# A change to a kernel

A Trainium2 kernel in raw Bass. Each change is traced through the code before it is run; then its result is given, and at the end why.

## The inputs

From the reference program:

~~~python
kernel_name = 'mk_flamingo_gated_d2_seqx_r4_2f54d1'
~~~

The reference program's inputs, by name, type and shape:

~~~text
x: float32 [8, 256, 512]
ctx_2048: float32 [8, 256, 512]
mask_Bx1xSxS_fk0: float32 [8, 1, 256, 256]
g_xattn: float32 [2]
g_ffn: float32 [2]
L0_ffn_gate_w: float32 [64, 512]
L0_ffn_w_gate: float32 [64, 352, 512]
L0_ffn_w_up: float32 [64, 352, 512]
L0_ffn_w_down: float32 [64, 512, 352]
L0_ffn_sh_gate: float32 [704, 512]
L0_ffn_sh_up: float32 [704, 512]
L0_ffn_sh_down: float32 [512, 704]
L1_xattn_Wq: float32 [512, 512]
L1_xattn_Wk: float32 [512, 512]
L1_xattn_Wv: float32 [512, 512]
L1_xattn_Wo: float32 [512, 512]
L1_xattn_gate: float32 [1, 32, 1, 1]
L1_ffn_router_weight: float32 [8, 512]
L1_ffn_router_bias: float32 [8]
L1_ffn_gate_up_proj: float32 [8, 512, 1024]
L1_ffn_gate_up_proj_bias: float32 [8, 1024]
L1_ffn_down_proj: float32 [8, 512, 512]
L1_ffn_down_proj_bias: float32 [8, 512]
~~~

## The kernel

This version passes the check below. Parts that the changes do not touch are left out, as marked.

~~~python
import concourse.bass as bass
from concourse import mybir
from contextlib import ExitStack
F32 = mybir.dt.float32
U32 = mybir.dt.uint32
F32R = mybir.dt.float32r
ALU = mybir.AluOpType
ACT = mybir.ActivationFunctionType
AX = mybir.AxisListType
ds = bass.ds
P = 128
B, S, D = 8, 256, 512
T = B * S
TT = T // P
ST = S // P
# ... lines 16 to 19 left out
CT = CAP // P
# ... lines 21 to 27 left out
NTOK = 512
NH, HD = 32, 16
E1, I1, K1 = 8, 512, 2
JT = 3
JC = JT * P
# ... lines 33 to 108 left out
def layer0_attention(nc, t, d):
    scale = D ** -0.5
    with ExitStack() as ctx:
        ph = Phase(nc, ctx, "a_")
        cn = [ph.sb(f"cn{p}", [P, ST, D]) for p in range(2)]
        ct = [ph.sb(f"ct{p}", [P, DC, S]) for p in range(2)]
        cts = [ph.sb(f"cts{p}", [P, DC, S]) for p in range(2)]
# ... lines 116 to 190 left out
        def _(pe):
            pe.sem_inc(x_added, ST)
            with pe.Fori(0, B // 2) as j:
                for p in range(2):
# ... lines 195 to 197 left out
                    for e in range(DC):
                        for s in range(ST):
                            mm = pe.matmul(score[e][:, :], cn[p][:, s, e * P:(e + 1) * P], q[p][:, s, :], start=(s == 0), stop=(s == ST - 1))
                        mm.then_inc(score_ready, 1)
                    for s in range(ST):
                        pe.wait_ge(x_added, ST * b + s + 1)
                        for e in range(DC):
                            if s == 0:
                                pe.wait_ge(ctx_scaled, DC * b + e + 1)
                            mm = pe.matmul(out[s][:, :], cts[p][:, e, s * P:(s + 1) * P], prob[p][:, e, :], start=(e == 0), stop=(e == DC - 1))
                        mm.then_inc(out_ready, 1)
def transposed_tile(pe, psum, src, t):
    for c in range(DC):
        mm = pe.transpose(psum[:, c * P:(c + 1) * P], src[:, c * P:(c + 1) * P], t.ident[:, :])
    return mm
# ... lines 213 to 230 left out
def route_and_share(nc, t, d):
    W = E0 + 2
    NF = len(FTS)
    NS = NTOK // P
    with ExitStack() as ctx:
# ... lines 236 to 311 left out
        def _(act):
            def copy_tile(i, p):
# ... lines 314 to 316 left out
                act.activation(xts[p][:, :], tp[p][:, :], ACT.Copy).then_inc(xts_ready, 1)
            def copy_logits(i, p):
                act.wait_ge(logit_ready, 2 + i + 1)
                act.activation(row(logit, i), lg[p][:, 0:E0], ACT.Copy).then_inc(logit_out, 1)
# ... lines 321 to 426 left out
        def _(pe):
            pe.sem_inc(tp_ready, 2)
            pe.sem_inc(logit_ready, 2)
            def turn(i, p, first=False):
                pe.wait_ge(xn_ready, i + 1)
                if not first:
                    pe.wait_ge(xts_ready, i - 1)
                transposed_tile(pe, tp[p], xns[p], t).then_inc(tp_ready, 1)
            def logits(i, p, first=False):
# ... lines 436 to 438 left out
                for c in range(DC):
                    mm = pe.matmul(lg[p][:, 0:E0], xts[p][:, c * P:(c + 1) * P], gate_wt[:, c, :], start=(c == 0), stop=(c == DC - 1))
                mm.then_inc(logit_ready, 1)
            pe.wait_ge(router_in, 32)
            turn(0, 0, first=True)
            for i in range(2):
                turn(i + 1, 1 - i, first=(i == 0))
                logits(i, i, first=True)
            with pe.Fori(1, TT // 2 - 1) as j:
                for p in range(2):
                    turn(2 * j + p + 1, 1 - p)
                    logits(2 * j + p, p)
            turn(TT - 1, 1)
            logits(TT - 2, 0)
            logits(TT - 1, 1)
            def up(n, k):
                f, m = FTS[k]
                pe.wait_ge(h_ready, n * NF + k + 1)
                for w, psum, done in ((wg, pg, gate_done), (wu, pu, up_done)):
                    for c in range(DC):
                        mm = pe.matmul(psum[k % 2][0:m, :], w[:, c, f:f + m], t.xt[:, c, ds(n * NTOK, NTOK)], start=(c == 0), stop=(c == DC - 1))
                    mm.then_inc(done, 1)
            def down(n):
                pe.wait_ge(h_ready, n * NF + NF + 2)
                for s in range(NS):
                    pe.wait_ge(x_added, n * NS + s + 1)
                    for k, (f, m) in enumerate(FTS):
                        mm = pe.matmul(po[s % 2][:, :], h[0:m, k, s * P:(s + 1) * P], wd[0:m, k, :], start=(k == 0), stop=(k == NF - 1))
                    mm.then_inc(out_done, 1)
# ... lines 468 to 473 left out
            for i in range(0, TT, TT // 2):
                pe.matmul(count[:, i:i + TT // 2, :], t.before[:, :], chosen[:, i:i + TT // 2, :], start=True, stop=False)
                mm = pe.matmul(count[:, i:i + TT // 2, :], t.ones[:, :], chosen_before[:, i:i + TT // 2, :], start=False, stop=True)
            mm.then_inc(counted, 1)
# ... lines 478 to 485 left out
def experts(nc, t, d):
    with ExitStack() as ctx:
        ph = Phase(nc, ctx, "e_")
        NF = len(FT0)
# ... lines 490 to 536 left out
        def _(act):
            def copy_rows(e, p):
                def body(n):
                    for s in range(n):
                        u = CT * e + s
                        act.wait_ge(tp_ready, 2 * CT + u + 1)
                        act.activation(xt[p][:, :, s * P:(s + 1) * P], tp[(CT * p + s) % 2][:, :].rearrange("p (c s) -> p c s", c=DC),
                                       ACT.Copy).then_inc(xt_ready, rest(n, s))
# ... lines 545 to 597 left out
        def _(pe):
# ... lines 599 to 607 left out
            def up(j, e, p):
                def body(n):
                    pe.wait_ge(weights_in[p], 16 * (2 + NF) * (j + 1))
                    pe.wait_ge(xt_ready, 2 + CT * (e + 1))
                    for k, (f, m) in enumerate(FT0):
# ... lines 613 to 615 left out
                        for c in range(DC):
                            mm = pe.matmul(pg[q][0:m, 0:n * P], wg[p][:, c, f:f + m], xt[p][:, c, 0:n * P], start=(c == 0), stop=(c == DC - 1))
                        mm.then_inc(gate_done, 1)
                        for c in range(DC):
                            mm = pe.matmul(pu[q][0:m, 0:n * P], wu[p][:, c, f:f + m], xt[p][:, c, 0:n * P], start=(c == 0), stop=(c == DC - 1))
                        mm.then_inc(up_done, 1)
                by_load(pe, e, body)
            def down(e, p):
                def body(n):
                    pe.wait_ge(h_ready, 2 + NF * (e + 1))
                    for s in range(n):
                        pe.wait_ge(eo_ready, CT * e + s + 1)
                        for k, (f, m) in enumerate(FT0):
                            mm = pe.matmul(po[(CT * p + s) % 2][:, :], h[p][0:m, k, s * P:(s + 1) * P], wd[p][0:m, k, :], start=(k == 0), stop=(k == NF - 1))
                        mm.then_inc(out_done, rest(n, s))
# ... lines 631 to 676 left out
                    i = 2 * j + p
                    dve.wait_ge(gathered[p], 16 * choices * (j + 1))
                    for k in range(choices):
                        xs = row(t.x, i)
                        w = t.weight[:, ds(i, 1), k:k + 1].rearrange("p o k -> p (o k)")
                        dve.scalar_tensor_tensor(out=xs, in0=y[p][:, k, :], scalar=w, in1=xs, op0=ALU.mult, op1=ALU.add).then_inc(y_used, 1)
                        dve.wait_ge(y_used, 2 * choices + choices * i + k + 1)
def layer0(nc, t, d):
    with ExitStack() as ctx:
        ph = Phase(nc, ctx, "m_")
        t.addr = ph.sb("addr", [P, TT, 8])
        t.weight = ph.sb("weight", [P, TT, K0])
        t.load = ph.sb("load", [P, E0], U32)
        with ExitStack() as inner:
            ph = Phase(nc, inner, "z_")
            t.zero = ph.sb("zero", [P, ZROWS * D])
            t.zeroed, = ph.sems("zeroed")
            layer0_attention(nc, t, d)
            route_and_share(nc, t, d)
        experts(nc, t, d)
        combine(nc, t, d, "c_", K0)
def layer1_attention(nc, t, d):
    NU = ST * NH // 2
    NM = NH // 8
    NG = NH // 4
    NP = 4
    LT = 3
    NR = 3 * NM * 4 // 2
    KT = 2 * ST
    SWAP = [i ^ (HD // 2) for i in range(32)]
    with ExitStack() as ctx:
        ph = Phase(nc, ctx, "q_")
        stats6 = ph.sb("stats6", [P, TT, 6])
        wq = ph.sb("wq", [P, DC, D])
        wk = ph.sb("wk", [P, DC, D])
        wv = ph.sb("wv", [P, DC, D])
        wo = ph.sb("wo", [P, NG, D])
        rope = ph.sb("rope", [P, 2, S])
        rep = ph.sb("rep", [P, 2, 2, 4, P], F32R)
        head_gate = ph.sb("head_gate", [P, NH // 2, 4])
        mask = ph.sb("mask", [P, ST, S])
        cxt = ph.sb("cxt", [P, DC, S])
        qs = ph.sb("qs", [P, NH // 2, S], F32R)
        ks = ph.sb("ks", [P, NH // 2, 2 * S], F32R)
        vv = ph.sb("vv", [P, KT, NH, HD])
        masked = ph.sb("masked", [P, 2, 2, S])
        xns = masked[:, :, :, :].rearrange("p a k s -> p a (k s)")
        top = ph.sb("top", [P, 4])
        ntop = [ph.sb(f"ntop{p}", [P, 4]) for p in range(2)]
        total = [ph.sb(f"total{p}", [P, 4]) for p in range(2)]
        share = [ph.sb(f"share{p}", [P, 4]) for p in range(2)]
        norm = [ph.sb(f"norm{p}", [P, 4]) for p in range(2)]
        prob = [ph.sb(f"prob{p}", [P, 2, 2 * S]) for p in range(NP)]
        probt, probt_at = [], []
        for p in range(2):
            probt_at.append(nc.sbuf_base)
            probt.append(ph.sb(f"probt{p}", [P, 4, KT, S]))
        turned, straight = ([x[:, k, :, :] for x in probt] for k in range(2))
        part_bytes = NM * S * 4
        high, low = ([nc.alloc_sbuf_tensor_at(f"q_{name}{p}", [P, NM, S], F32R, offset=probt_at[p] + k * part_bytes) for p in range(2)]
                     for name, k in (("high", 2), ("low", 3)))
        ots = ph.sb("ots", [P, NG, S])
        xt = prob[0][:, :, :].rearrange("p a (c s) -> p (a c) s", s=S)
        score = [ph.ps(f"score{p}", [P, 2, D]) for p in range(2)]
        tps = ph.ps("tps", [P, 2, D])
        ot = [ph.ps(f"ot{p}", [P, D]) for p in range(2)]
        ring = [tps[:, 0, :], tps[:, 1, :], ot[0][:, :], ot[1][:, :]]
        weights_in, ctx_in, mask_in, gates_ready, stats_ready, rstd_ready, xn_ready, xtp_ready, xt_ready = ph.sems(
            "weights_in ctx_in mask_in gates_ready stats_ready rstd_ready xn_ready xtp_ready xt_ready")
        q_done, k_done, ak_done, v_done, av_done, q_turned, k_turned, q_split, k_split, ak_high, ak_split, v_ready = ph.sems(
            "q_done k_done ak_done v_done av_done q_turned k_turned q_split k_split ak_high ak_split v_ready")
        rep_in, rep_ready, stack_done, stacked_act, stacked_dve = ph.sems("rep_in rep_ready stack_done stacked_act stacked_dve")
        score_ready, mask_used, top_ready, exp_ready, norm_ready, prob_ready, tps_ready, probt0_ready, probt1_ready, value_done = ph.sems(
            "score_ready mask_used top_ready exp_ready norm_ready prob_ready tps_ready probt0_ready probt1_ready value_done")
        ot_copied, out_ready, x_added, dve_step, pool_step, norm_seen, dve_seen = ph.sems("ot_copied out_ready x_added dve_step pool_step norm_seen dve_seen")
        block = ctx.enter_context(nc.Block())
        def stack_tiles(c):
            kind, m, a = c // 8, c // 4 % 2 * 2, c % 4
            dst = (qs[:, :, :], ks[:, :, 0:S], ks[:, :, S:2 * S])[kind]
            return kind, m, a, dst[:, 4 * m + a:4 * m + a + 5:4, :]
# ... lines 757 to 762 stand in the diff
                sp.dma_start(w[:, :, :], d[n].rearrange("(c p) n -> p c n", p=P)).then_inc(weights_in, 16)
            sp.dma_start(wo[:, :, :], d["wo"]).then_inc(weights_in, 16)
            sp.dma_start(rope[:, :, :], d["rope"]).then_inc(weights_in, 16)
            sp.dma_start(probt[0][:, 0:2, :, :].rearrange("p a k s -> p (a k s)"), d["rep"]).then_inc(rep_in, 16)
            sp.dma_start(head_gate[:, :, :], d["head_gate"]).then_inc(weights_in, 16)
            def load(b):
                sp.dma_start(cxt[:, :, :], d["ctx_t"][ds(b, 1), :, :].rearrange("o (c p) s -> p (o c) s", p=P)).then_inc(ctx_in, 16)
            def load_mask(b):
                sp.dma_start(mask[:, :, :], d["mask"][ds(b, 1), :, :].rearrange("o (t p) k -> p (o t) k", p=P)).then_inc(mask_in, 16)
            load(0)
            load_mask(0)
            with sp.Fori(1, B) as b:
                sp.wait_ge(av_done, b)
                load(b)
                sp.wait_ge(mask_used, b)
                load_mask(b)
        @block.gpsimd
        def _(pool):
            pool.wait_ge(stats_ready, 1)
            row_rstd(pool, Serial(pool, pool_step, 0, 2), t)
            pool.sem_inc(rstd_ready, 1)
            with pool.Fori(0, B) as b:
                for u in range(NU):
                    pool.wait_ge(norm_ready, b * NU + u + 1)
                    pool.sem_inc(norm_seen, 1)
                    for k in range(4):
                        half = prob[u % NP][:, k % 2, (k // 2) * S:(k // 2 + 1) * S]
                        pool.tensor_scalar(half, half, norm[u % 2][:, k:k + 1], 1.0, ALU.mult, ALU.mult).then_inc(prob_ready, 1)
        @block.scalar
        def _(act):
            act.wait_ge(weights_in, 6 * 16)
            act.activation(head_gate[:, :, 2:4], head_gate[:, :, 2:4], ACT.Tanh).then_inc(gates_ready, 1)
            def prologue(b):
                for s in range(ST):
                    act.wait_ge(xtp_ready, ST * b + s + 1)
                    act.activation(xt[:, :, s * P:(s + 1) * P], score[1][:, s, :].rearrange("p (c s) -> p c s", c=DC), ACT.Copy).then_inc(xt_ready, 1)
            prologue(0)
            def batch(b, last=False):
                def stack(c):
                    act.wait_ge(stack_done, NR * b + c + 1)
                    act.activation(stack_tiles(c)[3], ring[c % 4].rearrange("p (t s) -> p t s", s=S), ACT.Copy).then_inc(stacked_act, 1)
                def values(k):
                    act.activation(vv[:, k, :, :], score[1 - k // ST][:, k % ST, :].rearrange("p (h d) -> p h d", d=HD), ACT.Copy).then_inc(v_ready, 1)
                for c in range(0, 8, 2):
                    stack(c)
                act.wait_ge(ak_done, b + 1)
                act.wait_ge(stack_done, NR * b + 8)
                act.activation(high[0][:, :, :], score[0][:, :, :].rearrange("p a (m s) -> p (a m) s", s=S), ACT.Copy).then_inc(ak_high, 1)
                act.wait_ge(v_done, b + 1)
                for k in range(ST):
                    values(k)
                for c in range(8, 16, 2):
                    stack(c)
                act.wait_ge(av_done, b + 1)
                for k in range(ST, KT):
                    values(k)
                for c in range(16, NR, 2):
                    stack(c)
                for i in range(NU + LT + 2):
                    if i == NU + LT - 1:
                        if not last:
                            prologue(b + 1)
                    v = i - LT
                    if 0 <= v < NU:
                        act.wait_ge(tps_ready, b * NU + v + 1)
                        g, s, pr, pair = unit(v)
                        if g >= 2 and v % 4 == 0:
                            act.wait_ge(value_done, b * NG + g - 1)
                        act.activation(probt[g % 2][:, 2 * pr + 1, :, s * P:(s + 1) * P], tps[:, 1, :].rearrange("p (n q) -> p n q", q=P), ACT.Copy).then_inc(probt1_ready, 1)
                    if i < NU:
                        act.wait_ge(top_ready, b * NU + i + 1)
                        if i >= NP:
                            act.wait_ge(tps_ready, b * NU + i - NP + 1)
                        for k in range(4):
# ... lines 837 to 846 stand in the diff
        @block.vector
        def _(dve):
            row_stats(dve, Serial(dve, dve_step, 0, ROW_STATS), t, stats6)
            dve.sem_inc(stats_ready, 1)
            dve.wait_ge(gates_ready, 1)
            step = Serial(dve, dve_step, ROW_STATS, 1)
            step(dve.memset(head_gate[:, :, 0:2], 1.0))
            dve.wait_ge(rep_in, 16)
            dve.tensor_copy(rep[:, :, :, :, :].rearrange("p a b c q -> p (a b c q)"), probt[0][:, 0:2, :, :].rearrange("p a k s -> p (a k s)")).then_inc(rep_ready, 1)
            dve.wait_ge(rep_ready, 1)
            dve.wait_ge(rstd_ready, 1)
            steps = 2 * 4 + 4 * NU
            def normalise(b):
                for s in range(ST):
                    dve.tensor_scalar(xns[:, s, :], row(t.x, ST * b + s), t.mv_at(ST * b + s, 0), t.rstd_at(ST * b + s),
                                      ALU.subtract, ALU.mult).then_inc(xn_ready, 1)
            def rotary(b, step):
                for n, done, raw_read, split in ((0, q_done, q_turned, q_split), (1, k_done, k_turned, k_split)):
                    dve.wait_ge(done, b + 1)
                    raw = score[n][:, :, :].rearrange("p a (m s) -> p (a m) s", s=S)
                    cos = rope[:, 0, :].unsqueeze(1).to_broadcast([P, NM, S])
                    sin = rope[:, 1, :].unsqueeze(1).to_broadcast([P, NM, S])
                    dve.sem_inc(dve_seen, 1)
                    step(dve.stream_shuffle(turned[n].rearrange("p m s -> p (m s)"), score[n][:, :, :].rearrange("p a f -> p (a f)"), SWAP))
                    dve.tensor_tensor(straight[n], raw, cos, ALU.mult).then_inc(raw_read, 1)
                    step(dve.tensor_tensor(turned[n], turned[n], sin, ALU.mult))
                    step(dve.tensor_tensor(straight[n], straight[n], turned[n], ALU.add))
                    step(dve.tensor_copy(high[n][:, :, :], straight[n]))
                    dve.tensor_tensor(low[n][:, :, :], straight[n], high[n][:, :, :].bitcast(F32), ALU.subtract).then_inc(split, 1)
            normalise(0)
            step = Serial(dve, dve_step, ROW_STATS + 1, 8)
            rotary(0, step)
            step.close()
            def batch(b, last=False):
                step = Serial(dve, dve_step, ROW_STATS + 1 + 8 + b * steps, steps)
                def stack(c):
                    dve.wait_ge(stack_done, NR * b + c + 1)
                    dve.tensor_copy(stack_tiles(c)[3], ring[c % 4].rearrange("p (t s) -> p t s", s=S)).then_inc(stacked_dve, 1)
                for c in range(1, 8, 2):
                    stack(c)
                dve.wait_ge(ak_high, b + 1)
                dve.tensor_tensor(low[0][:, :, :], score[0][:, :, :].rearrange("p a (m s) -> p (a m) s", s=S), high[0][:, :, :].bitcast(F32), ALU.subtract).then_inc(ak_split, 1)
                for c in range(9, NR, 2):
                    stack(c)
                dve.wait_ge(mask_in, 16 * (b + 1))
                step(dve.tensor_scalar(mask[:, :, :], mask[:, :, :], FMIN, None, ALU.max))
                for i in range(NU + LT):
                    if i < NU:
                        g, s, pr, pair = unit(i)
                        dve.wait_ge(score_ready, b * NU + i + 1)
                        if i >= 2:
                            dve.wait_ge(exp_ready, 4 * (b * NU + i - 1))
                        dve.sem_inc(dve_seen, 1)
                        for k in range(2):
                            ins = dve.tensor_tensor_reduce(out=masked[:, i % 2, k, :], in0=score[i % 2][:, k, 0:S], in1=mask[:, s, :], scale=1.0,
                                                           scalar=FMIN, op0=ALU.add, op1=ALU.max, accum_out=top[:, k:k + 1])
                            if i == NU - 1 and k == 1:
                                ins.then_inc(mask_used, 1)
                            else:
                                step.later(ins)
                        step.later(dve.reduce_max(top[:, 2:4], score[i % 2][:, :, S:2 * S], axis=AX.X))
                        step.all()
                        if i == NU - 1:
                            dve.wait_ge(mask_used, b + 1)
                        dve.tensor_scalar(ntop[i % 2][:, :], top[:, :], -1.0, None, ALU.mult).then_inc(top_ready, 1)
                        dve.wait_ge(top_ready, b * NU + i + 1)
                    v = i - 1
                    if 0 <= v < NU:
                        g, s, pr, pair = unit(v)
                        if v >= 2:
                            dve.wait_ge(prob_ready, 4 * (b * NU + v - 1))
                        dve.wait_ge(exp_ready, 4 * (b * NU + v + 1))
                        step(dve.reciprocal(share[v % 2][:, :], total[v % 2][:, :]))
                        dve.tensor_tensor(norm[v % 2][:, :], share[v % 2][:, :], head_gate[:, pair, :], ALU.mult).then_inc(norm_ready, 1)
                    if v == NU - 1:
                        if not last:
                            normalise(b + 1)
                    v = i - LT
                    if 0 <= v < NU:
                        dve.wait_ge(tps_ready, b * NU + v + 1)
                        g, s, pr, pair = unit(v)
                        if g >= 2 and v % 4 == 0:
                            dve.wait_ge(value_done, b * NG + g - 1)
                        dve.tensor_copy(probt[g % 2][:, 2 * pr, :, s * P:(s + 1) * P], tps[:, 0, :].rearrange("p (n q) -> p n q", q=P)).then_inc(probt0_ready, 1)
                if not last:
                    rotary(b + 1, step)
                for s in range(ST):
                    dve.wait_ge(out_ready, ST * b + s + 1)
                    xs = row(t.x, ST * b + s)
                    dve.scalar_tensor_tensor(out=xs, in0=tps[:, s, :], scalar=t.gates[:, 2:3], in1=xs, op0=ALU.mult, op1=ALU.add).then_inc(x_added, 1)
                if last:
                    step.steps = 4 * NU
                step.close()
            with dve.Fori(0, B - 1) as b:
                batch(b)
            batch(B - 1, last=True)
        @block.tensor
        def _(pe):
            pe.wait_ge(weights_in, 6 * 16)
            def heads_by_position(psum, w, x):
                for m in range(NM):
                    for c in range(DC):
                        mm = pe.matmul(psum[:, m // 2, (m % 2) * S:(m % 2 + 1) * S], w[:, c, m * P:(m + 1) * P], x[:, c, :], start=(c == 0), stop=(c == DC - 1))
                return mm
            def positions_by_head(psum, w, x):
                for s in range(ST):
                    for c in range(DC):
                        mm = pe.matmul(psum[:, s, :], x[:, c, s * P:(s + 1) * P], w[:, c, :], start=(c == 0), stop=(c == DC - 1))
                return mm
            def turn(b):
                for s in range(ST):
                    pe.wait_ge(xn_ready, ST * b + s + 1)
                    transposed_tile(pe, score[1][:, s, :], xns[:, s, :], t).then_inc(xtp_ready, 1)
            def q_product(b):
                pe.wait_ge(xt_ready, ST * b + ST)
                heads_by_position(score[0], wq, xt).then_inc(q_done, 1)
            pe.sem_inc(x_added, ST)
            turn(0)
            q_product(0)
            heads_by_position(score[1], wk, xt).then_inc(k_done, 1)
            def batch(b, last=False):
                def stack(kind):
                    for c in range(8 * kind, 8 * kind + 8):
                        if c >= 4:
                            pe.wait_ge((stacked_act, stacked_dve)[c % 2], NR // 2 * b + c // 2 - 1)
                        _, m, a, _ = stack_tiles(c)
                        n = kind % 2
                        pe.matmul(ring[c % 4], rep[:, min(kind, 1), 0, a, :], high[n][:, m:m + 2, :].rearrange("p m s -> p (m s)"), start=True, stop=False)
                        pe.matmul(ring[c % 4], rep[:, min(kind, 1), 1, a, :], low[n][:, m:m + 2, :].rearrange("p m s -> p (m s)"), start=False, stop=True).then_inc(stack_done, 1)
                pe.wait_ge(q_turned, b + 1)
                pe.wait_ge(ctx_in, 16 * (b + 1))
                heads_by_position(score[0], wk, cxt).then_inc(ak_done, 1)
                pe.wait_ge(q_split, b + 1)
                pe.wait_ge(x_added, ST * (b + 1))
                stack(0)
                pe.wait_ge(k_turned, b + 1)
                positions_by_head(score[1], wv, xt).then_inc(v_done, 1)
                pe.wait_ge(k_split, b + 1)
                stack(1)
                pe.wait_ge(ak_split, b + 1)
                positions_by_head(score[0], wv, cxt).then_inc(av_done, 1)
                stack(2)
                pe.wait_ge(stacked_act, NR // 2 * (b + 1))
                pe.wait_ge(stacked_dve, NR // 2 * (b + 1))
                pe.wait_ge(v_ready, KT * (b + 1))
                for i in range(NU + LT + 1):
                    if i < NU:
                        g, s, pr, pair = unit(i)
                        if i >= 2:
                            pe.wait_ge(exp_ready, 4 * (b * NU + i - 1))
                        for k in range(2):
                            mm = pe.matmul(score[i % 2][:, k, :], qs[64 * k:64 * k + 64, pair, s * P:(s + 1) * P], ks[64 * k:64 * k + 64, pair, :], start=True, stop=True)
                        mm.then_inc(score_ready, 1)
                    if i == NU + LT - 1:
                        if not last:
                            turn(b + 1)
                    v = i - LT
                    if 0 <= v < NU:
                        pe.wait_ge(prob_ready, 4 * (b * NU + v + 1))
                        if v >= 1:
                            pe.wait_ge(probt0_ready, b * NU + v)
                            pe.wait_ge(probt1_ready, b * NU + v)
                        for k in range(2):
                            mm = transposed_tile(pe, tps[:, k, :], prob[v % NP][:, k, :], t)
                        mm.then_inc(tps_ready, 1)
# ... lines 1012 to 1028 stand in the diff
                for s in range(ST):
                    for g in range(NG):
                        mm = pe.matmul(tps[:, s, :], ots[:, g, s * P:(s + 1) * P], wo[:, g, :], start=(g == 0), stop=(g == NG - 1))
                    mm.then_inc(out_ready, 1)
            with pe.Fori(0, B - 1) as b:
                batch(b)
            batch(B - 1, last=True)
def moe1(nc, t, d):
    with ExitStack() as ctx:
        ph = Phase(nc, ctx, "v_")
        t.addr = ph.sb("addr", [P, TT, 8])
        t.weight = ph.sb("weight", [P, TT, K1])
        t.mix = ph.sb("mix", [P, TT, E1])
        t.job_expert = ph.sb("job_expert", [P, NJ], U32)
        t.jobs = ph.sb("jobs", [P, 4], U32)
        with ExitStack() as inner:
            ph = Phase(nc, inner, "u_")
            t.xn = ph.sb("xn", [P, TT, D])
            route1(nc, t, d)
            experts1(nc, t, d)
        combine_and_store(nc, t, d)
def route1(nc, t, d):
    W = E1 + 8 - K1
    with ExitStack() as ctx:
        ph = Phase(nc, ctx, "w_")
        stats6 = ph.sb("stats6", [P, TT, 6])
        router_t = ph.sb("router_t", [P, DC, E1])
        router_b = ph.sb("router_b", [P, E1])
        job_starts = ph.sb("job_starts", [P, E1, MJ])
        up_to = ph.sb("up_to", [P, E1, E1])
        job_number = ph.sb("job_number", [P, NJ])
        xns = [ph.sb(f"xns{p}", [P, D]) for p in range(2)]
        xts = [ph.sb(f"xts{p}", [P, D]) for p in range(2)]
        logit = ph.sb("logit", [P, TT, W])
        taken = ph.sb("taken", [P, TT, W])
        top = ph.sb("top", [P, TT, 8])
        expd = ph.sb("expd", [P, TT, E1])
        chosen = ph.sb("chosen", [P, TT, E1])
        chosen_before = ph.sb("chosen_before", [P, TT + 1, E1])
        place = ph.sb("place", [P, TT, E1])
        total = ph.sb("total", [P, TT])
        started = ph.sb("started", [P, E1, MJ])
        jobs_of = ph.sb("jobs_of", [P, E1])
        jobs_up_to = ph.sb("jobs_up_to", [P, E1, E1])
        job_end = ph.sb("job_end", [P, E1])
        slot_base = ph.sb("slot_base", [P, E1])
        ended = ph.sb("ended", [P, NJ, E1])
        job_counts = ph.sb("job_counts", [P, NJ])
        tp = [ph.ps(f"tp{p}", [P, D]) for p in range(2)]
        lg = [ph.ps(f"lg{p}", [P, D]) for p in range(2)]
        counts = ph.ps("counts", [P, D])
        count = counts[:, 0:TT * E1].rearrange("p (i e) -> p i e", e=E1)
        load = counts[:, TT * E1:(TT + 1) * E1]
        weights_in, stats_ready, rstd_ready, xn_ready, xn_copied, tp_ready, xts_ready, logit_ready, logit_out = ph.sems(
            "weights_in stats_ready rstd_ready xn_ready xn_copied tp_ready xts_ready logit_ready logit_out")
        exp_asked, exp_ready, mix_ready, chosen_ready, counted, dve_step, pool_step = ph.sems(
            "exp_asked exp_ready mix_ready chosen_ready counted dve_step pool_step")
        block = ctx.enter_context(nc.Block())
        def over(x, n=E1):
            return x.unsqueeze(2).to_broadcast([P, TT, n])
        @block.sync
        def _(sp):
            sp.dma_start(router_t[:, :, :], d["router_t"].rearrange("(c p) e -> p c e", p=P)).then_inc(weights_in, 16)
            sp.dma_start(router_b[:, :], d["router_b"]).then_inc(weights_in, 16)
            sp.dma_start(job_starts[:, :, :], d["job_starts"]).then_inc(weights_in, 16)
            sp.dma_start(up_to[:, :, :], d["up_to"]).then_inc(weights_in, 16)
            sp.dma_start(job_number[:, :], d["job_number"]).then_inc(weights_in, 16)
        @block.gpsimd
        def _(pool):
            pool.sem_inc(xn_copied, 2)
            pool.wait_ge(stats_ready, 1)
            row_rstd(pool, Serial(pool, pool_step, 0, 2), t)
            pool.sem_inc(rstd_ready, 1)
            with pool.Fori(0, TT // 2) as j:
                for p in range(2):
                    i = 2 * j + p
                    pool.wait_ge(xn_ready, i + 1)
                    pool.tensor_copy(row(t.xn, i), xns[p][:, :]).then_inc(xn_copied, 1)
        @block.scalar
        def _(act):
            def copy_tile(i, p):
                act.wait_ge(tp_ready, 2 + i + 1)
                act.wait_ge(logit_ready, i + 1)
                act.activation(xts[p][:, :], tp[p][:, :], ACT.Copy).then_inc(xts_ready, 1)
            def copy_logits(i, p):
                act.wait_ge(logit_ready, 2 + i + 1)
                act.activation(logit[:, ds(i, 1), 0:E1].rearrange("p o e -> p (o e)"), lg[p][:, 0:E1], ACT.Copy).then_inc(logit_out, 1)
# ... lines 1116 to 1190 left out
        def _(pe):
            pe.sem_inc(tp_ready, 2)
            pe.sem_inc(logit_ready, 2)
            def turn(i, p, first=False):
                pe.wait_ge(xn_ready, i + 1)
                if not first:
                    pe.wait_ge(xts_ready, i - 1)
                transposed_tile(pe, tp[p], xns[p], t).then_inc(tp_ready, 1)
            def logits(i, p, first=False):
# ... lines 1200 to 1202 left out
                for c in range(DC):
                    mm = pe.matmul(lg[p][:, 0:E1], xts[p][:, c * P:(c + 1) * P], router_t[:, c, :], start=(c == 0), stop=(c == DC - 1))
                mm.then_inc(logit_ready, 1)
            pe.wait_ge(weights_in, 5 * 16)
            turn(0, 0, first=True)
            for i in range(2):
                turn(i + 1, 1 - i, first=(i == 0))
                logits(i, i, first=True)
            with pe.Fori(1, TT // 2 - 1) as j:
                for p in range(2):
                    turn(2 * j + p + 1, 1 - p)
                    logits(2 * j + p, p)
            turn(TT - 1, 1)
# ... lines 1216 to 1221 left out
def experts1(nc, t, d):
    NF = I1 // P
    with ExitStack() as ctx:
# ... lines 1225 to 1293 left out
        def _(act):
            n = job_count(act)
            for k in range(DC):
                act.wait_ge(mt_ready, k + 1)
                act.activation(mixt[:, k * D:(k + 1) * D], mt[k][0:E1, :], ACT.Copy).then_inc(mixt_ready, 1)
            def copy_rows(job, p):
                for s in range(JT):
                    act.wait_ge(tp_ready, JT * job + s + 1)
                    act.activation(xt[p][:, :, s * P:(s + 1) * P], tp[(JT * p + s) % 2][:, :].rearrange("p (c s) -> p c s", c=DC),
                                   ACT.Copy).then_inc(xt_ready, 1)
# ... lines 1304 to 1374 left out
        def _(pe):
# ... lines 1376 to 1382 left out
            def up(j, job, p):
                pe.wait_ge(weights_in[p], 32 * (j + 1))
                pe.wait_ge(xt_ready, 2 + JT * (job + 1))
                for k in range(NF):
                    pe.wait_ge(up0_ready, NF * job + k + 1)
                    for half, psum, done in ((0, pg, gate_done), (1, pu, up_done)):
                        for c in range(DC):
                            mm = pe.matmul(psum[k % 2][:, 0:JC], wgu[p][:, c, half, k * P:(k + 1) * P], xt[p][:, c, :], start=(c == 0), stop=(c == DC - 1))
                        mm.then_inc(done, 1)
            def down(job, p):
                pe.wait_ge(h_ready, NF * (job + 1))
                for s in range(JT):
                    pe.wait_ge(eo_ready, JT * job + s + 1)
                    for k in range(NF):
                        mm = pe.matmul(po[(JT * p + s) % 2][:, :], h[p][:, k, s * P:(s + 1) * P], wd[p][:, k, :], start=(k == 0), stop=(k == NF - 1))
                    mm.then_inc(out_done, 1)
            for k in range(DC):
                for i in range(DC * k, DC * (k + 1)):
                    mm = pe.transpose(mt[k][0:E1, (i % DC) * P:(i % DC + 1) * P], t.mix[:, i, :], t.ident[:, :])
                mm.then_inc(mt_ready, 1)
# ... lines 1403 to 1470 left out
        t.before = ph.sb("before", [P, P])
# ... lines 1472 to 1478 left out
def kernel(**inputs):
# ... lines 1480 to 1487 left out
    for h in range(NH):
        wo[32 * (h % 4):32 * (h % 4) + HD, h // 4, :] = a["L1_xattn_Wo"][HD * h:HD * (h + 1), :]
    inv = 1.0 / 10000.0 ** (np.arange(0, HD, 2, dtype=np.float32) / HD)
    angle = np.outer(np.arange(S, dtype=np.float32), inv)
    angle = np.concatenate([angle, angle], -1)
    sign = np.where(np.arange(HD) < HD // 2, -1.0, 1.0).astype(np.float32)
    cos, sin = (np.tile(x.astype(np.float32).T, (128 // HD, 1)) for x in (np.cos(angle), np.sin(angle) * sign))
    rope = np.stack([cos, sin], 1)
    rep = np.zeros((128, 2, 2, 4, 128), np.float32)
    for a1 in range(4):
        for a0 in range(2):
            for j in range(4):
                for r in range(HD):
                    rep[HD * (2 * a1 + a0) + r, 0, j % 2, a1, 64 * a0 + HD * j + r] = HD ** -0.5
                    rep[HD * (2 * a1 + a0) + r, 1, j // 2, a1, 64 * a0 + HD * j + r] = 1
    head_gate = np.zeros((128, NH // 2, 4), np.float32)
    head_gate[:, :, 2:4] = a["L1_xattn_gate"].reshape(NH // 2, 2)
    arrays = {
# ... lines 1506 to 1518 left out
        "mask": a["mask_Bx1xSxS_fk0"].reshape(B, S, S),
# ... lines 1520 to 1538 left out
~~~

## The check

Each version is built for the chip and then run in the instruction-level simulator with its race detector on. The run must end, and the outputs must be finite and agree with the reference within bounds. A version can fail by a data race, a semaphore race, a deadlock, NaN or inf, wrong values, a read of memory that it has not written, or a refusal by the build. The simulator fills memory that was never written with NaN and refuses most reads of bytes that still belong to an earlier tile.

## Change 1, to the kernel above

~~~diff
--- before.py
+++ after.py
@@ -757,6 +757,11 @@
         def unit(u):
             g, s, pr = u // 4, u // 2 % 2, u % 2
             return g, s, pr, 2 * g + pr
+        def value_parts(i):
+            v = i - LT - 4
+            if v == NU - 4:
+                return [(NG - 1, n) for n in range(KT)]
+            return [(v // 4, v % 4)] if 0 <= v < NU - 4 else []
         @block.sync
         def _(sp):
             for w, n in ((wq, "wq"), (wk, "wk"), (wv, "wv")):
@@ -837,10 +842,10 @@
                             src = masked[:, i % 2, k, :] if k < 2 else score[i % 2][:, k - 2, S:2 * S]
                             act.activation(prob[i % NP][:, k % 2, (k // 2) * S:(k // 2 + 1) * S], src, ACT.Exp,
                                            bias=ntop[i % 2][:, k:k + 1], accum_out=total[i % 2][:, k:k + 1]).then_inc(exp_ready, 1)
-                    v = i - LT - 2
-                    if v >= 0 and v % 4 == 3:
-                        act.wait_ge(value_done, b * NG + v // 4 + 1)
-                        act.activation(ots[:, v // 4, :], ot[v // 4 % 2][:, 0:S], ACT.Copy).then_inc(ot_copied, 1)
+                    for g, n in value_parts(i - 1):
+                        if n == KT - 1:
+                            act.wait_ge(value_done, b * NG + g + 1)
+                            act.activation(ots[:, g, :], ot[g % 2][:, 0:S], ACT.Copy).then_inc(ot_copied, 1)
             with act.Fori(0, B - 1) as b:
                 batch(b)
             batch(B - 1, last=True)
@@ -1012,17 +1017,16 @@
                     if i == NU + LT - 1:
                         if not last:
                             q_product(b + 1)
-                    v = i - LT - 1
-                    if v >= 0 and v % 4 == 3:
-                        g = v // 4
-                        pe.wait_ge(probt0_ready, b * NU + v + 1)
-                        pe.wait_ge(probt1_ready, b * NU + v + 1)
-                        if g >= 2:
-                            pe.wait_ge(ot_copied, b * NG + g - 1)
-                        for n in range(KT):
-                            for c in range(4):
-                                mm = pe.matmul(ot[g % 2][32 * c:32 * c + HD, 0:S], vv[:, n, 4 * g + c, :], probt[g % 2][:, c, n, :], start=(n == 0), stop=(n == KT - 1))
-                        mm.then_inc(value_done, 1)
+                    for g, n in value_parts(i):
+                        if n == 0:
+                            pe.wait_ge(probt0_ready, b * NU + 4 * g + 4)
+                            pe.wait_ge(probt1_ready, b * NU + 4 * g + 4)
+                            if g >= 2:
+                                pe.wait_ge(ot_copied, b * NG + g - 1)
+                        for c in range(4):
+                            mm = pe.matmul(ot[g % 2][32 * c:32 * c + HD, 0:S], vv[:, n, 4 * g + c, :], probt[g % 2][:, c, n, :], start=(n == 0), stop=(n == KT - 1))
+                        if n == KT - 1:
+                            mm.then_inc(value_done, 1)
                 if not last:
                     heads_by_position(score[1], wk, xt).then_inc(k_done, 1)
                 pe.wait_ge(ot_copied, NG * (b + 1))
~~~

### Trace

1. The diff, hunk by hunk.
 - Hunk 1 adds a Python helper `value_parts(i)` returning (group, key tile) pairs. It touches no memory.
 - Hunk 2 (scalar engine) changes when `ot[g % 2]` (a PSUM bank) is copied into `ots[:, g, :]`. It uses `value_done` and `ot_copied`.
 - Hunk 3 (tensor engine) splits each group's 16 value matmuls into four parts of four, spread over iterations. It reads `vv` and `probt[g % 2]`, writes `ot[g % 2]`, waits on `probt0_ready`, `probt1_ready` and `ot_copied`, and increments `value_done`.

2. Schedule of `value_parts`. ST=2 and NH=32, so NU=32, NG=8, KT=4, LT=3, and v = i-7.
 - i=7..10 give (0,0)..(0,3), and i=11..14 give group 1.
 - v=27 at i=34 gives (6,3).
 - v=28 = NU-4 at i=35 gives all four parts of group 7.
 - The PE loop is `range(NU + LT + 1)`, i=0..35, so every part is issued once. The ACT loop runs to i=36 with `value_parts(i - 1)`, so its last argument is 35.
 - Groups 0..6 therefore occupy i=4g+7 to 4g+10. The old code issued a whole group at i=4g+7, so group 6 stood at i=31 and now ends at i=34.

3. Semaphore counts. `value_done` rises once per group, at n=3, so 8 per batch as before. `ot_copied` also rises 8 per batch. The closing `pe.wait_ge(ot_copied, NG * (b + 1))` is still met.

4. Does splitting a group break accumulation? `start=(n == 0)` and `stop=(n == KT - 1)` are unchanged, and the four c outputs start at partitions 0, 32, 64 and 96, one quadrant each. The Trainium skill's PSUM page says `first_mm` clears a bank over the written quadrants only. Between parts, PE writes `score`, `tps` and possibly the other parity's bank. Groups run one after another, and `turn(b + 1)` and `q_product(b + 1)` write `score[1]` and `score[0]`. Between its parts nothing else starts a group in `ot[g % 2]`, so the partial sums survive.

5. Is `ot` reused before its copy? Group 2 at i=15 waits `ot_copied >= 8b+1`, which is group 0's copy. ACT makes that copy at its own i=11, after `value_done >= 8b+1`. Group 7 at i=35 waits for 8b+6, which is group 5, copied at ACT i=31. Group 6 is copied at ACT i=35 and group 7 at i=36. The write is held behind the read each time.

6. Is `probt` complete before n=0? Part (0,0) at i=7 waits `probt0_ready` and `probt1_ready >= 32b+4`, so units 0..3 are copied on both engines. Those copies depend on transposes issued by PE at i=3..6. Group 7 at i=35 waits for 32b+32, whose last transpose was at i=34. Later parts n=1..3 need no more, because the wait covers all units of the group.

7. Deadlock through delayed `value_done`? Units of group g+2 begin with v=4g+8. ACT and DVE copy them at their iteration 4g+11 and wait `value_done >= 8b+g+1`. PE issues that increment at i=4g+10. PE's i=4g+11 transposes also come after it in program order. For g=0, PE i=10 waits on nothing that ACT or DVE iteration 11 must supply: `prob_ready` there is for v=7, and its `probt` waits are for v=6. The queues advance, and the overwrite of `probt[0]` by group 2 is held until group 0 is fully read.

8. `probt` has another writer inside the same batch: `rotary(b + 1, step)`. The declarations are `turned, straight = ([x[:, k, :, :] for x in probt] for k in range(2))`, and `high` and `low` are placed at `probt_at[p]` plus 2 and 3 parts. So `turned[0]` is `probt[0][:, 0, :, :]`, and n=0 of rotary fills all of `probt[0]`. Which wait keeps it behind the value matmuls of group 6, the last even group?

9. DVE's waits near there. In the loop, `value_done` is waited for only at `g >= 2 and v % 4 == 0`. The last is v=28 at i=31, with value 8b+6, so group 5. At i=34 it waits for `tps_ready >= 32b+32`, from PE's i=34 transposes, and copies into `probt[1]`. Then, if not last, rotary does `dve.wait_ge(done, b + 1)` with its argument b+1, that is `q_done >= b+2`. `dve.sem_inc(dve_seen, 1)` waits for nothing visible, and `Serial` is given only `dve_step`. Then `dve.stream_shuffle(turned[n]...)` writes `probt[0][:, 0, :, :]`.

10. PE's order at i=34 is: scores none (i >= NU), `turn(b + 1)`, transposes for v=31, `q_product(b + 1)` ending in `.then_inc(q_done, 1)`, then `for g, n in value_parts(i)` with (6,3). Its c=0 matmul reads `probt[0][:, 0, 3, :]` as the moving operand, and c=1..3 read the other heads' n=3 tiles.
 - The increment sits on the last matmul of `q_product`, which precedes these four reads in the queue.
 - The tensor engine page says matmuls start and complete in program order. `q_done` therefore covers parts (6,0) to (6,2), issued at i=31..33, but not (6,3).
 - In the previous code all of group 6 was at i=31, so `q_done` covered it.

11. Could some other wait close it? The increment after (6,3) is `value_done` to 8b+7. Only ACT waits on that, for its copy at i=35, and DVE's next wait tied to it is `out_ready`, after rotary. `ak_high` and `ak_split` belong to the next batch. `probt0_ready` runs from DVE to PE, the wrong direction. No path orders the (6,3) reads before DVE's shuffle.
 - In bytes, `turned[0]` spans 4·256 fp32 values per partition of head 0, and the c=0 read covers the last 256 of them. They overlap.
 - The next rotary writes, `straight[0]`, `high[0]` and `low[0]`, overlap c=1..3 in the same way, though later in time.

12. Is `probt[1]` exposed too? rotary n=1 waits for `k_done >= b+2`, issued after the PE loop and so after group 7 at i=35. That half is ordered.

13. Operands and shapes in the new matmuls match the removed ones: 16 output rows at 32c and 256 columns. `ots` is read after all eight copies, so no unwritten data is read.

14. Weighing. The only break is the unordered pair in steps 9 and 10: PE reads `probt[0]` for (6,3) while DVE's `stream_shuffle` may write it. It is present in every batch with a successor, b=0..6. The values could still come out right on some timing, but a race detector needs only the missing order. No build refusal or hang precedes it. The forecast is a data race on `probt[0]`.

Verdict before the run: it fails with a data race (chance of passing: 5 in 100).

### Result

The version failed with a data race.

~~~text
RaceCondition: Single-core race (core 0)
WRITE(q_probt0) without proper synchronization with prior op READ(q_probt0) which is PE instruction #3561, but this WRITE is only synchronized with PE instructions through #3560.
Prior Instruction I-7251 :  PE Matmult out=[dt.float32@q_ot0_set:[[512, 16], [1, 256]]] in=[dt.float32@q_probt0_set+768:[[4096, 128], [1, 256]], dt.float32@q_vv_set+1920:[[2048, 128], [1, 16]]] start_tensor_calc=False stop_tensor_calc=True tile_size=(128, 32) tile_position=(0, 0) 
Current Instruction I-5703 : DVE StreamShuffle out=[dt.float32@q_probt0_set:[[4096, 128], [1, 1024]]] in=[dt.float32@q_score0_set:[[1024, 128], [1, 1024]]] mask=(8, 9, 10, 11, 12, 13, 14, 15, 0, 1, 2, 3, 4, 5, 6, 7, 24, 25, 26, 27, 28, 29, 30, 31, 16, 17, 18, 19, 20, 21, 22, 23)  update:S[q_dve_step]++1
~~~

## Trying a fix

Steps 8 to 11 found it: offset 768 in `q_probt0` is part (6,3), PE #3561; `StreamShuffle` is ordered only through #3560, the `q_done` increment. DVE must wait for group 6's `value_done`, before `rotary`; an `act` or `pe` wait would not hold DVE back.

~~~diff
--- before.py
+++ after.py
@@ -935,4 +935,5 @@
                         dve.tensor_copy(probt[g % 2][:, 2 * pr, :, s * P:(s + 1) * P], tps[:, 0, :].rearrange("p (n q) -> p n q", q=P)).then_inc(probt0_ready, 1)
                 if not last:
+                    dve.wait_ge(value_done, b * NG + NG - 1)
                     rotary(b + 1, step)
                 for s in range(ST):
~~~

The count 8b+7 arrives on the last matmul of group 6, so every read of `probt[0]` precedes all the writes of rotary n=0. The later increment to 8b+8 is also PE's, in order, so the wait is safe. At i=34 PE needs only earlier DVE work and the ACT prologue, so no deadlock is expected. Group 7 stays covered by `k_done`. The remaining risk is a race elsewhere that this one hid. Chance of passing: 93 in 100.

The patched version passed the check.

The pass confirms that the added `value_done` wait supplies the missing order, and that no second fault appears in the simulator; the patched version was not run on a chip. It cures the fault and keeps the split. The only order it adds is (6,3) before rotary's first pass, which overwrites what (6,3) reads. A wait on DVE is not the only cure: issuing `q_product(b + 1)` after the `value_parts(i)` loop would put (6,3) ahead of the `q_done` increment.

"PE needs only earlier DVE work and the ACT prologue" is false: the transposes also need Pool's `prob_ready` and ACT's `probt1_ready`. Neither of these depends on DVE work after the new wait, so the forecast of no deadlock stands.

## Why change 1 failed

The deciding rule comes from code and page: a semaphore covers only instructions up to the one that carries it, and the Trainium skill's TensorE page has matmuls complete in program order. Before change 1, all of group 6 stood at i = 31, ahead of `q_product(b + 1)`, and that order protected `probt[0]`.

On a chip the order is equally missing, and the overview page calls unsynchronised access to the same memory a real hazard; whether the timing corrupts values is not run.

The trace in hindsight. The forecast before the first run was right, and by the true cause. Step 10 decided it, with steps 8 and 9.

Step 11 is false in "DVE's next wait tied to it is `out_ready`, after rotary". The `k_done` wait in rotary's second pass comes earlier and also follows (6,3) in PE order, as step 12 uses it; it is still too late for the first pass.

The later overlaps of c = 1..3 with `straight[0]`, `high[0]` and `low[0]` belong to the same fault, and the patched version orders them too. Its pass agrees with steps 3 to 7, which found the counts, accumulation and slot reuse sound.

To carry over. When part of a matmul group is moved later in the PE queue, check what each later writer of the same buffer waits for, including where the buffer is reused under another name. Let at least one wait ahead of the write count an increment carried by the matmul that makes the last moved read, or by a later matmul. Other waits of that writer may still be met earlier, as `q_done` is in the patched version.
